# A change to a kernel

A Trainium2 kernel in raw Bass. Each change is traced through the code before it is run; then its result is given, and at the end why.

## The inputs

From the reference program:

~~~python
kernel_name = 'mk_gnn_preln_d1_gnn_r8_573406'
_drawn_inputs = setup_inputs
def setup_inputs(seed: int=0):
    np.random.seed(seed)
    _w = jnp.asarray
    def _rec_inputs():
        import jax
        import jax.numpy as jnp
        _gk = jax.random.key(seed)
        x = -0.000202 + 1 * jax.random.normal(jax.random.fold_in(_gk, 1), (6250, 128), jnp.float32)
        src = jax.random.randint(jax.random.fold_in(_gk, 2), (200000,), 0, 6250, jnp.int32)
        dst = jnp.minimum((6250 * jax.random.uniform(jax.random.fold_in(_gk, 3), (200000,)) ** 2.0).astype(jnp.int32), 49999)
        _o = jnp.argsort(dst, stable=True)
        src = src[_o]
        dst = dst[_o]
        edge_attr_128 = -5.16925e-05 + 1.00005 * jax.random.normal(jax.random.fold_in(_gk, 12), (200000, 128), jnp.float32)
        return (x, src, dst, edge_attr_128)
    x, src, dst, edge_attr_128 = _rec_inputs()
    def _L0_gnn_setup():
        import jax, jax.numpy as jnp
        import numpy as np
        C = 128
        N_NODES = 6250
        N_EDGES = 100000
        BN_EPS = 1e-05
        def batchnorm(h, w, b):
            mu = jnp.mean(h, axis=0)
            var = jnp.mean((h - mu) ** 2, axis=0)
            return (h - mu) * jax.lax.rsqrt(var + BN_EPS) * w + b
        key = jax.random.key(seed)
        ks = jax.random.split(key, 10)
        lim1 = 1.0 / np.sqrt(2 * C)
        lim2 = 1.0 / np.sqrt(2 * C)
        return {'x': jax.random.normal(ks[0], (N_NODES, C), dtype=jnp.float32), 'edge_index': jax.random.randint(ks[1], (2, N_EDGES), 0, N_NODES), 'edge_attr': jax.random.normal(ks[2], (N_EDGES, C), dtype=jnp.float32), 'u': jax.random.normal(ks[3], (256, C), dtype=jnp.float32), 'batch': jax.random.randint(ks[4], (N_NODES,), 0, 256), 'w1': jax.random.uniform(ks[5], (C, 2 * C), jnp.float32, -lim1, lim1), 'b1': jax.random.uniform(ks[6], (C,), jnp.float32, -lim1, lim1), 'bn1_w': jnp.ones((C,), jnp.float32), 'bn1_b': jnp.zeros((C,), jnp.float32), 'w2': jax.random.uniform(ks[7], (C, 2 * C), jnp.float32, -lim2, lim2), 'b2': jax.random.uniform(ks[8], (C,), jnp.float32, -lim2, lim2), 'bn2_w': jnp.ones((C,), jnp.float32), 'bn2_b': jnp.zeros((C,), jnp.float32)}
    _L0_gnn_all = _L0_gnn_setup()
    _L0_gnn_in = {k: v for k, v in _L0_gnn_all.items() if k in ('u', 'w1', 'b1', 'bn1_w', 'bn1_b', 'w2', 'b2', 'bn2_w', 'bn2_b')}
    del _L0_gnn_all
    return {'x': x, 'src': src, 'dst': dst, 'edge_attr_128': edge_attr_128, 'L0_gnn_u': _L0_gnn_in['u'], 'L0_gnn_w1': _L0_gnn_in['w1'], 'L0_gnn_b1': _L0_gnn_in['b1'], 'L0_gnn_bn1_w': _L0_gnn_in['bn1_w'], 'L0_gnn_bn1_b': _L0_gnn_in['bn1_b'], 'L0_gnn_w2': _L0_gnn_in['w2'], 'L0_gnn_b2': _L0_gnn_in['b2'], 'L0_gnn_bn2_w': _L0_gnn_in['bn2_w'], 'L0_gnn_bn2_b': _L0_gnn_in['bn2_b']}
def setup_inputs(seed=0):
    import zlib
    import numpy as np
    out = dict(_drawn_inputs(seed))
    spreads = {'L0_gnn_bn1_w': (1.0, 0.586),
     'L0_gnn_bn1_b': (0.0, 0.8),
     'L0_gnn_bn2_w': (1.0, 0.2),
     'L0_gnn_bn2_b': (0.0, 0.1)}
    factors = {'L0_gnn_b1': 8.0, 'L0_gnn_b2': 8.0}
    for name, (base, spread) in spreads.items():
        noise = np.random.default_rng([zlib.crc32(name.encode()), seed]).standard_normal(out[name].shape)
        drawn = base * np.exp(spread * noise) if base else spread * noise
        out[name] = jnp.asarray(drawn.astype(out[name].dtype))
    for name, factor in factors.items():
        out[name] = (out[name] * factor).astype(out[name].dtype)
    return out
~~~

## The kernel

This version passes the check below. Parts that the changes do not touch are left out, as marked.

~~~python
from contextlib import ExitStack
import concourse.bass as bass
from concourse import mybir
F32 = mybir.dt.float32
BF16 = mybir.dt.bfloat16
I32 = mybir.dt.int32
U32 = mybir.dt.uint32
ALU = mybir.AluOpType
ACT = mybir.ActivationFunctionType
AX_X = mybir.AxisListType.X
ds = bass.ds
P = 128
K = 4
GE = P * K
U = 12
H = 3
CU = U // H
EB = 6
NPS = 3
PU = U // 2
WIN = 48
HALF = 64
BANK = 512
LN_EPS = 1e-5
BN_EPS = 1e-5
LT = 7
def wait(eng, sem, value):
    if isinstance(value, int) and value <= 0:
        return
    eng.wait_ge(sem, value)
def norm(it, s, unroll):
    return it + s // unroll, s % unroll
def exists(it):
    return not (isinstance(it, int) and it < 0)
def gnn_kernel(nc, x, src, dst, edge_attr, w1, b1, bn1_w, bn1_b, w2, b2, bn2_w, bn2_b, out):
    N, C = x.shape
    E = edge_attr.shape[0]
    assert C == P
    NT = -(-N // P)
    NP = NT * P
    N_LAST = N - (NT - 1) * P
    LTURNS = NT // LT
    assert LTURNS * LT == NT
    FULL = E // GE
    TURNS = FULL // U
    SHORT = FULL - TURNS * U
    assert TURNS >= 3 and SHORT == EB and FULL % H == 0
    TAIL_ROWS = (E - FULL * GE) // K
    assert 0 < TAIL_ROWS < P and FULL * GE + TAIL_ROWS * K == E
    GROUPS = FULL + 1
    BLK = -(-GROUPS // P)
    B_ROWS = FULL - (BLK - 1) * P
    TAIL_E = TAIL_ROWS * K
    TAIL = (TURNS, SHORT)
    CHUNKS = FULL // H
    SWIN = BANK
    NWIN = -(-N // SWIN)
    TABLE = max(NWIN * SWIN, N + WIN)
    PARTS = TURNS - 1
    COLS = -(-N // PARTS)
    assert PARTS <= P and PARTS * COLS <= TABLE and 2 * GE + 2 * COLS <= GROUPS * K
    CH = BANK
    CHF = N // CH
# ... lines 64 to 66 left out
    CH_TAIL = N - CHF * CH
    assert CH_TAIL <= P
    p_dram = nc.dram_tensor("p_table", [NP, C], F32, kind="Internal").ap()
    z_dram = nc.dram_tensor("z_edges", [CHUNKS + 1, P, H * GE], F32, kind="Internal").ap()
    cnt_dram = nc.dram_tensor("counts", [PARTS * COLS], F32, kind="Internal").ap()
    inv_dram = nc.dram_tensor("inverse_counts", [PARTS * COLS], F32, kind="Internal").ap()
    base_dram = nc.dram_tensor("base_row_dram", [BLK * P], I32, kind="Internal").ap()
    with ExitStack() as ctx:
        def sb(name, shape, dt=F32):
            return ctx.enter_context(nc.sbuf_tensor(name, shape, dt))
        def sem(name):
            return ctx.enter_context(nc.semaphore(name))
        ps = ctx.enter_context(nc.psum_tensor("ps", [P, 8, BANK], F32))
# ... lines 80 to 99 left out
        IB = BLK * GE
# ... lines 101 to 235 left out
        def count(it, s):
            return it * U + s
# ... lines 238 to 242 left out
        def uses(it, s, depth):
            return it * (U // depth) + s // depth
        def edge_turns(eng, turn):
            turn(0, U)
            with eng.Fori(1, TURNS) as it:
                turn(it, U)
            turn(TURNS, SHORT)
        def node_turns(eng, turn, first=0, last=LTURNS):
            turn(first)
            with eng.Fori(first + 1, last) as it:
                turn(it)
        def load_indices(eng, raw_idx, ids, landed):
            b0 = (BLK - 1) * P * GE
            eng.dma_start(raw_idx[:, 0:BLK - 1, :], ids[0:b0].rearrange("(j g e) -> g j e", g=P, e=GE)).then_inc(landed, 16)
            eng.dma_start(raw_idx[0:B_ROWS, BLK - 1, :], ids[b0:FULL * GE].rearrange("(g e) -> g e", e=GE)).then_inc(landed, 16)
            eng.dma_start(raw_idx[B_ROWS:B_ROWS + 1, BLK - 1, 0:TAIL_E],
                          ids[FULL * GE:E].rearrange("(g e) -> g e", g=1)).then_inc(landed, 16)
            eng.dma_start(raw_idx[B_ROWS:B_ROWS + 1, BLK - 1, TAIL_E:GE],
                          ids[FULL * GE:FULL * GE + GE - TAIL_E].rearrange("(g e) -> g e", g=1)).then_inc(landed, 16)
        def node_chunks(eng, step):
            for s in range(U3):
                step(0, s, CH)
            with eng.Fori(1, TURNS3) as it:
                for s in range(U3):
                    step(it, s, CH)
            step(TURNS3, 0, CH_TAIL)
        block = ctx.enter_context(nc.Block())
        @block.sync
        def _(sp):
            def load_x(t0, t1, landed):
                sp.dma_start(x_sb[:, t0:t1, :], x[t0 * P:t1 * P, :].rearrange("(t p) c -> p t c", p=P)).then_inc(landed, 16)
# ... lines 274 to 286 left out
            def turn_a(it):
                sp.wait_ge(p_added, it + 1)
                sp.dma_start(p_view[:, ds(it, 1), :, :].rearrange("p n t c -> p (n t) c"),
                             p_st.rearrange("p (t c) -> p t c", c=C)).then_inc(p_out, 16)
# ... lines 291 to 293 left out
            def load_edges(it, c):
                n = count(it, c * H)
                half = c % 2
                wait(sp, e_turned, n - EB + H)
                sp.dma_start(e_buf[:, half * H:(half + 1) * H, :], e_full[:, ds(n, H), :]).then_inc(e_in[half], 16)
            def store_z(it, c):
                half = c % 2
                wait(sp, z_saved, count(it, c * H + H))
                sp.dma_start(z_dram[ds(it * CU + c, 1), :, :].rearrange("n p f -> (n p) f"),
                             z_buf[:, half * H:(half + 1) * H, :].rearrange("p a b -> p (a b)")).then_inc(z_out[half], 16)
            def turn_b(it, groups, base_step=False):
                for c in range(groups // H):
                    load_edges(it, c)
                    if base_step and c == 1:
                        sp.wait_ge(base_ready, 1)
                        sp.dma_start(base_dram.rearrange("(j g) -> g j", g=P), base_i[:, :], allow_slow_non_contiguous=True).then_inc(base_out, 16)
                        sp.wait_ge(base_out, 16)
                        sp.dma_start(base_row[:, :], base_dram.rearrange("(o g) -> o g", o=1)).then_inc(base_in, 16)
                    before, slot = norm(it, c - 2, CU)
                    if exists(before):
                        store_z(before, slot)
            turn_b(0, U, base_step=True)
            with sp.Fori(1, TURNS) as it:
                turn_b(it, U)
            turn_b(TURNS, SHORT)
            n_tail = FULL // H % CU
            sp.wait_ge(e_turned, FULL - H)
            sp.dma_start(e_buf[0:TAIL_ROWS, 0, :], e_tail).then_inc(e_in[0], 16)
            for c in range(n_tail - 2, n_tail):
                store_z(TURNS, c)
            sp.wait_ge(z_saved, GROUPS)
            sp.dma_start(z_dram[CHUNKS, :, 0:TAIL_E], z_buf[:, 0, 0:TAIL_E]).then_inc(z_out[0], 16)
            sp.wait_ge(e_turned, GROUPS)
            for landed in z_out:
                sp.wait_ge(landed, 16 * U)
            def all_z_stored():
                sp.wait_ge(z_out[0], 16 * (CHUNKS // 2 + 1))
                sp.wait_ge(z_out[1], 16 * (CHUNKS // 2))
            def load_z(it, c):
                if isinstance(it, int) and it == 0 and c == 2:
                    all_z_stored()
                    sp.wait_ge(z_counted, GROUPS)
                wait(sp, elu_ready, (it - 1) * PU + -(-(c * H + H) // 2))
                sp.dma_start(zi_buf[:, c * H:(c + 1) * H, :].rearrange("p a b -> p (a b)"),
                             z_dram[ds(it * CU + c, 1), :, :].rearrange("n p f -> (n p) f")).then_inc(z_in[c], 16)
            def invert_counts():
                sp.dma_start(cnt_dram.rearrange("(o n) -> o n", o=1), agg[0:1, 1, 0:PARTS * COLS]).then_inc(cnt_out, 16)
                sp.wait_ge(cnt_out, 16)
                sp.dma_start(cnt_part, cnt_dram.rearrange("(p n) -> p n", p=PARTS)).then_inc(cnt_in, 16)
                sp.wait_ge(cnt_step, 3)
                sp.dma_start(inv_dram.rearrange("(p n) -> p n", p=PARTS), inv_part).then_inc(inv_out, 16)
            def take_inverse(n):
                sp.dma_start(agg[:, 1, ds(n * COLS, COLS)], inv_dram[ds(n * COLS, COLS)].partition_broadcast(P)).then_inc(inv_in, 16)
            def turn_c(it, groups):
                for c in range(groups // H):
                    load_z(it, c)
                    if not isinstance(it, int) and c == 0:
                        sp.wait_ge(inv_out, 16)
                        take_inverse(it - 1)
                if isinstance(it, int) and it == 0:
                    sp.wait_ge(cnt_added, GROUPS + 1)
                    invert_counts()
            sp.wait_ge(flag_ready, 1)
            wide = sp.value_load(flag[0:1, 0:1], min_val=0, max_val=N)
            with sp.If(wide < WIN):
                edge_turns(sp, turn_c)
                sp.wait_ge(elu_ready, (TURNS - 1) * PU + -(-(SHORT + 1) // 2))
                sp.dma_start(zi_buf[:, SHORT, 0:TAIL_E], z_dram[CHUNKS, :, 0:TAIL_E]).then_inc(z_in[SHORT // H], 16)
            with sp.Else():
                all_z_stored()
                sp.wait_ge(z_counted, GROUPS)
                with sp.Fori(0, CHUNKS) as n:
                    for s in range(H):
                        sp.wait_ge(slow_elu, n * H + s + 1)
                        sp.dma_start(e_buf[:, 0, :], z_dram[ds(n, 1), :, s * GE:(s + 1) * GE].rearrange("n p f -> (n p) f")).then_inc(slow_in, 16)
                sp.wait_ge(slow_elu, FULL + 1)
                sp.dma_start(e_buf[:, 0, 0:TAIL_E], z_dram[CHUNKS, :, 0:TAIL_E]).then_inc(slow_in, 16)
                sp.wait_ge(slow_added, GROUPS * NWIN + 1)
                invert_counts()
                sp.wait_ge(inv_out, 16)
                with sp.Fori(0, PARTS) as n:
                    take_inverse(n)
            def store_res(it, s):
                wait(sp, res_ready, it * U3 + s + 1)
                sp.dma_start(out_full[:, ds(it * U3 + s, 1), :, :].rearrange("p n t c -> p (n t) c"),
                             res_buf[:, s, :].rearrange("p (t c) -> p t c", c=C)).then_inc(res_out[s], 16)
            with sp.Fori(0, TURNS3) as it:
                for s in range(U3):
                    store_res(it, s)
            sp.wait_ge(res_ready, CHF + 1)
            sp.dma_start(out[CHF * CH:N, :], res_buf[0:CH_TAIL, 0, 0:C]).then_inc(res_out[0], 16)
            sp.wait_ge(res_out[0], 16 * (TURNS3 + 1))
            for s in range(1, U3):
                sp.wait_ge(res_out[s], 16 * TURNS3)
        @block.gpsimd
        def _(pool):
            pool.memset(src_raw[:, BLK - 1, :], 0).then_inc(idx_cleared, 1)
            pool.memset(dst_raw[:, BLK - 1, :], 0).then_inc(idx_cleared, 1)
            pool.memset(x_sb[:, NT - 1, :], 0.0).then_inc(x_cleared, 1)
            pool.memset(ident[:, :], 0.0).then_inc(ident_zero, 1)
            pool.memset(ones_bf[:, :], 1.0).then_inc(consts_ready, 1)
            for const, value in ((minus_half, -0.5), (minus_one, -1.0), (ln_eps, LN_EPS)):
                pool.memset(const[:, :], value).then_inc(consts_ready, 1)
            pool.iota(iota[:, :], [[1, SWIN]], base=0, channel_multiplier=0,
                      allow_small_or_imprecise_dtypes=True).then_inc(consts_ready, 1)
            pool.wait_ge(ident_zero, 1)
            pool.affine_select(out=ident[:, :], in_=ident[:, :], compare_op=ALU.not_equal, fill=1.0,
                               base=0, pattern=[[-1, P]], channel_multiplier=1).then_inc(consts_ready, 1)
            pool.wait_ge(consts_ready, 6)
            for i in range(LTURNS):
                tiles = slice(i * LT, (i + 1) * LT)
                pool.wait_ge(ln_step, (i + 1) * LT)
                pool.tensor_tensor(rstd[:, tiles], ln_mv[:, tiles, 1], ln_eps[:, :], ALU.add).then_inc(ln_root, 1)
                pool.wait_ge(ln_root, 3 * i + 1)
                pool.tensor_tensor(rstd[:, tiles], rstd[:, tiles], minus_half[:, :], ALU.pow).then_inc(ln_root, 1)
                pool.wait_ge(ln_root, 3 * i + 2)
                pool.tensor_tensor(ln_bias[:, tiles], ln_mv[:, tiles, 0], rstd[:, tiles], ALU.mult).then_inc(ln_root, 1)
                pool.wait_ge(ln_root, 3 * i + 3)
                pool.tensor_tensor(ln_bias[:, tiles], ln_bias[:, tiles], minus_one[:, :], ALU.mult).then_inc(ln_ready, 1)
            def take_indices(it, c, n):
                for s in range(c * H, c * H + H):
                    wait(pool, g_in[s], 16 * K * it)
                pool.tensor_copy(idx_now[:, c * H:c * H + n, :], src_idx[:, ds(count(it, c * H), n), :]).then_inc(idx_copied, 1)
            def gather(s, rows):
                for k in range(K):
                    pool.indirect_dma_start(
                        out=g_buf[0:rows, s, k * C:(k + 1) * C], out_offset=None,
                        in_=p_dram[:, :],
                        in_offset=bass.IndirectOffsetOnAxis(ap=idx_now[0:rows, s, k:k + 1].bitcast(U32), axis=0),
                    ).then_inc(g_in[s], 16)
            def turn_b(it, groups):
                for c in range(groups // H):
                    pool.wait_ge(idx_copied, it * CU + c + 1)
                    wait(pool, z_ready, count(it - 1, c * H + H))
                    if isinstance(it, int) and it == 0 and c == 1:
                        pool.wait_ge(idx_kept, BLK)
                    if isinstance(it, int) and it == TURNS and c == groups // H - 1:
                        take_indices(TURNS, c + 1, 1)
                    else:
                        take_indices(*norm(it, c + 1, CU), H)
                    for s in range(c * H, c * H + H):
                        gather(s, P)
            pool.wait_ge(idx_kept, 1)
            take_indices(0, 0, H)
            pool.wait_ge(p_out, 16 * LTURNS)
            edge_turns(pool, turn_b)
            pool.wait_ge(idx_copied, CHUNKS + 1)
            pool.wait_ge(z_ready, count(TURNS - 1, SHORT + 1))
            gather(SHORT, TAIL_ROWS)
            pool.wait_ge(bn_step, 1)
            pool.tensor_scalar(bn_k[:, 0:1], bn_mv[:, 1:2], BN_EPS, None, ALU.add).then_inc(bn_root, 1)
            pool.wait_ge(bn_root, 1)
            pool.tensor_tensor(bn_k[:, 0:1], bn_k[:, 0:1], minus_half[:, 0:1], ALU.pow).then_inc(bn_root, 1)
            def line(it, q, groups, cols):
                m = it * PU + q
                for c in sorted({2 * q // H, (2 * q + groups - 1) // H}):
                    pool.wait_ge(z_in[c], 16 * (it + 1))
                wait(pool, elu_turned, m - NPS + 1)
            def line_now(it, q, groups, cols):
                f = q % NPS * 2
                pool.tensor_scalar(f_buf[:, f:f + 2, :].rearrange("p a b -> p (a b)")[:, 0:cols],
                                   zi_buf[:, 2 * q:2 * q + 2, :].rearrange("p a b -> p (a b)")[:, 0:cols],
                                   bn_k[:, 1:2], bn_k[:, 4:5], ALU.mult, ALU.add).then_inc(lin_ready, 1)
            def add_window(it, s):
                n = count(it, s)
                base = pool.value_load(base_row[0:1, ds(n, 1)], min_val=0, max_val=N - 1)
                wait(pool, win_copied, it * PU + s // 2 + 1)
                wait(pool, win_added, n)
                table = agg[:, 0, ds(base, WIN)]
                pool.tensor_tensor(table, table, win_sum[:, s // 2 % 2, s % 2, :], ALU.add).then_inc(win_added, 1)
            def turn_c(it, groups):
                for q in range(groups // 2):
                    after, slot = norm(it, q + 2, PU)
                    following = (after, slot, 2, 2 * GE)
                    if isinstance(it, int) and it == TURNS and slot == SHORT // 2:
                        following = (TURNS, slot, 1, TAIL_E)
                    ends = isinstance(it, int) and it == TURNS and slot > SHORT // 2
                    if not ends:
                        line(*following)
                    for s in range(2 * q - 6, 2 * q - 4):
                        before, slot = norm(it, s, U)
                        if exists(before):
                            add_window(before, slot)
                    if not ends:
                        line_now(*following)
            pool.wait_ge(flag_ready, 1)
            pool.wait_ge(base_in, 16)
            pool.wait_ge(bn1_ready, 1)
            wide = pool.value_load(flag[0:1, 0:1], min_val=0, max_val=N)
            with pool.If(wide < WIN):
                pool.wait_ge(z_ready, GROUPS)
                for q in range(2):
                    line(0, q, 2, 2 * GE)
                    line_now(0, q, 2, 2 * GE)
                edge_turns(pool, turn_c)
                for s in range(SHORT + 1):
                    add_window(*norm(TURNS, s, U))
                pool.wait_ge(win_added, GROUPS)
            with pool.Else():
                pool.wait_ge(slow_added, GROUPS * NWIN + 1)
            pool.wait_ge(inv_in, 16 * PARTS)
            def ratio(it, s, cols):
                n = it * U3 + s
                cs = ds(n * CH, cols)
                wait(pool, mean_ready, n - U3 + 1)
                pool.tensor_tensor(ratio_buf[:, s, 0:cols], agg[:, 0, cs], agg[:, 1, cs], ALU.mult).then_inc(ratio_ready, 1)
            node_chunks(pool, ratio)
            pool.wait_ge(bn_step, 6)
            pool.tensor_scalar(bn2_k[:, 0:1], bn2_mv[:, 1:2], BN_EPS, None, ALU.add).then_inc(bn_root, 1)
            pool.wait_ge(bn_root, 3)
            pool.tensor_tensor(bn2_k[:, 0:1], bn2_k[:, 0:1], minus_half[:, 0:1], ALU.pow).then_inc(bn_root, 1)
        @block.tensor
        def _(pe):
            pe.wait_ge(consts_ready, 6)
            pe.wait_ge(w_in, 32)
            for i, w in enumerate((w1_sb, w2_sb)):
                for j in range(2):
                    last = pe.transpose(ps[:, 6, (2 * i + j) * C:(2 * i + j + 1) * C], w[:, j * C:(j + 1) * C], ident[:, :])
            last.then_inc(w_turned, 1)
            def turn_indices(what, ready, value, first):
                pe.wait_ge(ready, value)
                for n in range(first, first + BLK):
                    if n >= 2:
                        pe.wait_ge(idx_kept, n - 1)
                    for k in range(K):
                        last = pe.transpose(ps[:, 7 - n % 2, k * P:(k + 1) * P], what[:, n - first, k:GE:K], ident[:, :])
                    last.then_inc(idx_turned, 1)
            tr_bank = ps[:, 0:2, :].rearrange("p a b -> p (a b)")
            p_bank = ps[:, 2:4, :].rearrange("p a b -> p (a b)")
            pe.wait_ge(wT_ready, 2)
            def turn_a(it):
                wait(pe, hT_copied, it)
                for t in range(LT):
                    pe.wait_ge(h_ready, it * LT + t + 1)
                    last = pe.transpose(tr_bank[:, t * P:(t + 1) * P], h_st[:, t * P:(t + 1) * P], ident[:, :])
                last.then_inc(h_turned, 1)
                pe.wait_ge(hT_copied, it + 1)
                wait(pe, p_added, it)
                for t in range(LT):
                    last = pe.matmul(p_bank[:, t * P:(t + 1) * P], hT_st[:, t * P:(t + 1) * P], wT[:, 0, :], start=True, stop=True)
                last.then_inc(p_product, 1)
            node_turns(pe, turn_a)
            turn_indices(src_f, idx_float, 1, 0)
            turn_indices(rel_f, rel_ready, BLK, BLK)
            turn_indices(dst_f, rel_ready, BLK, 2 * BLK)
            pe.wait_ge(span_step, 2)
            pe.wait_ge(idx_kept, 3 * BLK)
            pe.transpose(ps[0:1, 6, 0:P], dspan1[:, 0:1], ident[:, :]).then_inc(span_turned, 1)
            pe.wait_ge(p_added, LTURNS)
            pe.wait_ge(flag_ready, 1)
            def turn_edges(it, s, rows):
                n = count(it, s)
                if s % H == 0:
                    pe.wait_ge(e_in[s // H % 2], 16 * (uses(it, s, EB) + 1))
                wait(pe, eT_ready, n - NPS + 1)
                for k in range(K):
                    last = pe.transpose(edge_bank[s % NPS][:, k * rows:(k + 1) * rows],
                                        e_buf[0:rows, s % EB, k * C:(k + 1) * C], ident[0:rows, 0:rows])
                last.then_inc(e_turned, 1)
            def product(it, s, rows):
                n = count(it, s)
                bank = z_bank[s % NPS]
                pe.wait_ge(eT_ready, n + 1)
                wait(pe, z_saved, n - NPS + 1)
                pe.matmul(bank[:, 0:K * rows], wT[:, 1, :], t_buf[:, s % NPS, 0:K * rows], start=True, stop=False)
                pe.wait_ge(g_in[s], 16 * K * (it + 1))
                for k in range(K):
                    last = pe.matmul(bank[:, k * rows:(k + 1) * rows], g_buf[0:rows, s, k * C:(k + 1) * C],
                                     ident[0:rows, 0:rows], start=False, stop=(k == K - 1))
                last.then_inc(z_ready, 1)
            def window_counts(it, s, rows):
                n = count(it, s)
                pe.wait_ge(cnt_hot, n + 1)
                wait(pe, cnt_added, n)
                for k in range(K):
                    last = pe.matmul(win_bank[s % 2][:, 0:WIN], ones_bf[0:rows, :], hot_bf[0:rows, s % NPS, k, :],
                                     start=(k == 0), stop=(k == K - 1))
                last.then_inc(cnt_ready, 1)
            def turn_b(it, groups):
                for s in range(groups):
                    if isinstance(it, int) and it == TURNS and s == groups - 1:
                        turn_edges(*TAIL, TAIL_ROWS)
                    else:
                        turn_edges(*norm(it, s + 1, U), P)
                    window_counts(it, s, P)
                    product(it, s, P)
            turn_edges(0, 0, P)
            edge_turns(pe, turn_b)
            window_counts(*TAIL, TAIL_ROWS)
            product(*TAIL, TAIL_ROWS)
            pe.wait_ge(z_saved, GROUPS)
            pe.wait_ge(cnt_added, GROUPS + 1)
            pair_bank = [ps[:, 2 * b:2 * b + 2, :] for b in range(2)]
            def turn_elu(it, q, groups, rows):
                m = it * PU + q
                f = q % NPS * 2
                pe.wait_ge(elu_ready, m + 1)
                wait(pe, elu_edges, m - 2 + 1)
                for g in range(groups):
                    for k in range(K):
                        last = pe.transpose(pair_bank[q % 2][0:rows, g, k * C:(k + 1) * C],
                                            f_buf[:, f + g, k * rows:(k + 1) * rows], ident[:, :])
                last.then_inc(elu_turned, 1)
            def windows(it, q, groups, rows):
                m = it * PU + q
                pe.wait_ge(elu_edges, m + 1)
                pe.wait_ge(hot_ready, m + 1)
                wait(pe, rows_copied, m - 2 + 1)
                for k in range(K):
                    for g in range(groups):
                        last = pe.matmul(ps[g * HALF:(g + 1) * HALF, 4 + q % 2, 0:C], one_hot[0:rows, q % NPS, g, k, :],
                                         m_buf[0:rows, q % NPS * 2 + g, k * C:(k + 1) * C],
                                         start=(k == 0), stop=(k == K - 1), tile_position=(0, g * HALF))
                last.then_inc(win_ready, 1)
            def turn_windows(it, q, groups):
                m = it * PU + q
                used = groups * HALF
                pe.wait_ge(rows_copied, m + 1)
                wait(pe, win_copied, m - 2 + 1)
                pe.transpose(ps[:, 6 + q % 2, 0:used], win_rows[0:used, q % 2, :], ident[0:used, 0:used]).then_inc(win_turned, 1)
            def turn_c(it, groups):
                for q in range(groups // 2):
                    turn_elu(it, q, 2, P)
                    before, slot = norm(it, q - 2, PU)
                    if exists(before):
                        turn_windows(before, slot, 2)
                    before, slot = norm(it, q - 1, PU)
                    if exists(before):
                        windows(before, slot, 2, P)
            pe.wait_ge(flag_ready, 1)
            wide = pe.value_load(flag[0:1, 0:1], min_val=0, max_val=N)
            with pe.If(wide < WIN):
                edge_turns(pe, turn_c)
                turn_elu(TURNS, SHORT // 2, 1, TAIL_ROWS)
                turn_windows(TURNS, SHORT // 2 - 2, 2)
                windows(TURNS, SHORT // 2 - 1, 2, P)
                windows(TURNS, SHORT // 2, 1, TAIL_ROWS)
                turn_windows(TURNS, SHORT // 2 - 1, 2)
                turn_windows(TURNS, SHORT // 2, 1)
            with pe.Else():
                def slow_group(n, rows):
                    pe.wait_ge(slow_elu, n + 2)
                    for k in range(K):
                        last = pe.transpose(edge_bank[0][0:rows, k * C:(k + 1) * C],
                                            z_buf[:, 0, k * rows:(k + 1) * rows], ident[:, :])
                    last.then_inc(slow_turned, 1)
                    with pe.Fori(0, NWIN) as w:
                        pe.wait_ge(slow_edges, n + 1)
                        step = n * NWIN + w
                        pe.wait_ge(slow_hot, step + 1)
                        pe.wait_ge(slow_added, step + 1)
                        hot = z_buf[0:rows, 2:2 + K, :]
                        for k in range(K):
                            pe.matmul(win_bank[0][:, :], g_buf[0:rows, 0, k * C:(k + 1) * C], hot[:, k, :],
                                      start=(k == 0), stop=(k == K - 1))
                        for k in range(K):
# ... lines 650 to 655 left out
            def node_product(it, s, cols):
                n = it * U3 + s
                pe.wait_ge(mean_ready, n + 1)
                wait(pe, y_kept, n - U3 + 1)
                cs = ds(n * CH, cols)
                pe.matmul(y_bank[s][:, 0:cols], wT[:, 2, :], hT[:, cs], start=True, stop=False)
                pe.matmul(y_bank[s][:, 0:cols], wT[:, 3, :], t_buf[:, s, 0:cols], start=False, stop=True).then_inc(y_ready, 1)
            def turn_nodes(it, s, cols):
                n = it * U3 + s
                pe.wait_ge(yelu_ready, n + 1)
                wait(pe, res_ready, n - U3 + 1)
                for t in range(-(-cols // P)):
                    rows = min(P, cols - t * P)
                    last = pe.transpose(turn_bank[s][0:rows, t * C:(t + 1) * C], node_buf[:, s, t * P:t * P + rows], ident[:, :])
                last.then_inc(yelu_turned, 1)
# ... lines 671 to 673 left out
        def _(act):
# ... lines 675 to 677 left out
            def keep_indices(kept, first):
                for n in range(first, first + BLK):
                    j = n - first
                    act.wait_ge(idx_turned, n + 1)
                    size = min(P, GROUPS - j * P)
                    act.activation(kept[:, j * P:j * P + size, :].rearrange("p g k -> p k g"),
                                   ps[:, 7 - n % 2, :].rearrange("p (k g) -> p k g", k=K)[:, :, 0:size], ACT.Copy).then_inc(idx_kept, 1)
            tr_bank = ps[:, 0:2, :].rearrange("p a b -> p (a b)")
            def rectify(it):
                act.wait_ge(ln_ready, it + 1)
                wait(act, h_turned, it)
                for t in range(LT):
                    act.activation(h_st[:, t * P:(t + 1) * P], x_sb[:, ds(it * LT + t, 1), :].rearrange("p n c -> p (n c)"),
                                   ACT.Relu, bias=ln_bias[:, ds(it * LT + t, 1)], scale=rstd[:, ds(it * LT + t, 1)]).then_inc(h_ready, 1)
            def copy_hT(it):
                act.wait_ge(h_turned, it + 1)
                wait(act, p_product, it)
                wait(act, hT_saved, it)
                act.activation(hT_st, tr_bank[:, 0:LT * P], ACT.Copy).then_inc(hT_copied, 1)
            def turn_a(it):
                rectify(it)
                copy_hT(it)
# ... lines 700 to 703 left out
            def keep_eT(it, s, rows):
                n = count(it, s)
                act.wait_ge(e_turned, n + 1)
                wait(act, z_ready, n - NPS + 1)
                act.activation(t_buf[:, s % NPS, 0:K * rows], edge_bank[s % NPS][:, 0:K * rows], ACT.Copy).then_inc(eT_ready, 1)
            def keep_z(it, s, rows):
                n = count(it, s)
                act.wait_ge(z_ready, n + 1)
                if s % H == 0:
                    wait(act, z_out[s // H % 2], 16 * uses(it, s, EB))
                wait(act, z_counted, n - EB + 1)
                act.activation(z_buf[:, s % EB, 0:K * rows], z_bank[s % NPS][:, 0:K * rows], ACT.Copy).then_inc(z_saved, 1)
            def turn_b(it, groups):
                for s in range(groups):
                    keep_eT(it, s, P)
                    before, slot = norm(it, s - 1, U)
                    if exists(before):
                        keep_z(before, slot, P)
            edge_turns(act, turn_b)
            keep_eT(*TAIL, TAIL_ROWS)
            keep_z(TURNS, SHORT - 1, P)
            keep_z(*TAIL, TAIL_ROWS)
            def exponent(it, q, groups, cols):
                m = it * PU + q
                for c in sorted({2 * q // H, (2 * q + groups - 1) // H}):
                    act.wait_ge(z_in[c], 16 * (it + 1))
                wait(act, elu_ready, m - NPS + 1)
                act.activation(x_buf[q % NPS][:, 0:cols],
                               zi_buf[:, 2 * q:2 * q + 2, :].rearrange("p a b -> p (a b)")[:, 0:cols], ACT.Exp,
                               bias=bn_k[:, 3:4], scale=bn_k[:, 1:2]).then_inc(exp_ready, 1)
            def keep_elu(it, q, groups, rows):
                m = it * PU + q
                act.wait_ge(elu_turned, m + 1)
                wait(act, win_ready, m - NPS + 1)
                f = q % NPS * 2
                b = q % 2 * 2
                act.activation(m_buf[0:rows, f:f + groups, :], ps[0:rows, b:b + groups, :], ACT.Copy).then_inc(elu_edges, 1)
            def turn_c(it, groups):
                for q in range(groups // 2):
                    if isinstance(it, int) and it == TURNS and q == SHORT // 2 - 1:
                        exponent(TURNS, SHORT // 2, 1, TAIL_E)
                    else:
                        exponent(*norm(it, q + 1, PU), 2, 2 * GE)
                    before, slot = norm(it, q - 1, PU)
                    if exists(before):
                        keep_elu(before, slot, 2, P)
            act.wait_ge(flag_ready, 1)
            wide = act.value_load(flag[0:1, 0:1], min_val=0, max_val=N)
# ... lines 752 to 759 left out
                def slow_group(n, rows):
                    act.wait_ge(slow_in, 16 * (n + 1))
                    act.activation(t_buf[:, 0, 0:K * rows], e_buf[:, 0, 0:K * rows], ACT.Exp,
                                   bias=bn_k[:, 3:4], scale=bn_k[:, 1:2]).then_inc(slow_exp, 1)
                    act.wait_ge(slow_turned, n + 2)
                    act.wait_ge(slow_win, n * NWIN + 1)
                    act.activation(g_buf[0:rows, 0, :], edge_bank[0][0:rows, :], ACT.Copy).then_inc(slow_edges, 1)
# ... lines 767 to 769 left out
            def keep_y(it, s, cols):
                n = it * U3 + s
                act.wait_ge(y_ready, n + 1)
                act.activation(hT[:, ds(n * CH, cols)], y_bank[s][:, 0:cols], ACT.Identity, bias=vecs[:, 2:3]).then_inc(y_kept, 1)
            def node_exponent(it, s, cols):
                n = it * U3 + s
                wait(act, yelu_turned, n - U3 + 1)
                act.activation(t_buf[:, s, 0:cols], hT[:, ds(n * CH, cols)], ACT.Exp,
                               bias=bn2_k[:, 3:4], scale=bn2_k[:, 1:2]).then_inc(yexp_ready, 1)
                act.activation(node_buf[:, s, 0:cols], hT[:, ds(n * CH, cols)], ACT.Identity,
                               bias=bn2_k[:, 4:5], scale=bn2_k[:, 1:2]).then_inc(ylin_ready, 1)
# ... lines 781 to 784 left out
        def _(dve):
            p_bank = ps[:, 2:4, :].rearrange("p a b -> p (a b)")
            def layer_statistics(it):
                for t in range(it * LT, it * LT + LT):
                    dve.bn_stats(ln_st[:, t, :], x_sb[:, t, :])
                dve.drain()
                for t in range(it * LT, it * LT + LT):
                    dve.bn_aggr(ln_mv[:, t, :], ln_st[:, t, :]).then_inc(ln_step, 1)
            def node_table(it):
                dve.wait_ge(hT_copied, it + 1)
                dve.tensor_copy(hT[:, ds(it * LT * P, LT * P)], hT_st).then_inc(hT_saved, 1)
                dve.wait_ge(p_product, it + 1)
                wait(dve, p_out, 16 * it)
                dve.tensor_tensor(p_st.rearrange("p (t c) -> p t c", c=C), p_bank[:, 0:LT * P].rearrange("p (t c) -> p t c", c=C),
                                  b1_rows[:, :].unsqueeze(1).to_broadcast([P, LT, C]), ALU.add).then_inc(p_added, 1)
# ... lines 800 to 804 left out
            AHEAD = 3
# ... lines 806 to 839 left out
            def statistics(it, s, rows):
                n = count(it, s)
                dve.wait_ge(z_saved, n + 1)
                dve.bn_stats(stats[:, ds(n, 1), :].rearrange("p n f -> p (n f)"), z_buf[:, s % EB, 0:K * rows]).then_inc(z_counted, 1)
            def hot(matrix, n, groups, rows):
                return dve.tensor_tensor(
                    matrix,
                    rel_dst[0:rows, ds(n, groups), :].rearrange("p n k -> p (n k)").unsqueeze(2).to_broadcast([rows, groups * K, WIN]),
                    iota[0:rows, 0:WIN].unsqueeze(1).to_broadcast([rows, groups * K, WIN]),
                    ALU.is_equal)
            def count_hot(it, s, rows):
                n = count(it, s)
                wait(dve, cnt_ready, n - NPS + 1)
                hot(hot_bf[0:rows, s % NPS, :, :], n, 1, rows).then_inc(cnt_hot, 1)
            def add_counts(it, s):
                n = count(it, s)
                base = dve.value_load(base_row[0:1, ds(n, 1)], min_val=0, max_val=N - 1)
                dve.wait_ge(cnt_ready, n + 1)
                dve.wait_ge(cnt_added, n + 1)
                table = agg[:, 1, ds(base, WIN)]
                dve.tensor_tensor(table, table, win_bank[s % 2][:, 0:WIN], ALU.add).then_inc(cnt_added, 1)
            def turn_b(it, groups):
                for s in range(groups):
                    count_hot(it, s, P)
                    before, slot = norm(it, s - 1, U)
                    if exists(before):
                        add_counts(before, slot)
                        statistics(before, slot, P)
            edge_turns(dve, turn_b)
            count_hot(*TAIL, TAIL_ROWS)
            add_counts(TURNS, SHORT - 1)
            statistics(TURNS, SHORT - 1, P)
            add_counts(*TAIL)
            statistics(*TAIL, TAIL_ROWS)
            def bn_constants(mv, k, weight, bias, first, root):
                dve.wait_ge(bn_root, root)
                dve.tensor_tensor(k[:, 1:2], k[:, 0:1], weight, ALU.mult).then_inc(bn_step, 1)
                dve.wait_ge(bn_step, first + 1)
                dve.tensor_tensor(k[:, 2:3], mv[:, 0:1], k[:, 1:2], ALU.mult).then_inc(bn_step, 1)
                dve.wait_ge(bn_step, first + 2)
                dve.tensor_tensor(k[:, 3:4], bias, k[:, 2:3], ALU.subtract).then_inc(bn_step, 1)
                dve.wait_ge(bn_step, first + 3)
                dve.tensor_scalar(k[:, 4:5], k[:, 3:4], 1.0, None, ALU.add).then_inc(bn_step, 1)
                dve.wait_ge(bn_step, first + 4)
            dve.wait_ge(z_counted, GROUPS)
            dve.bn_aggr(bn_mv[:, :], stats[:, :, :].rearrange("p n f -> p (n f)")).then_inc(bn_step, 1)
            bn_constants(bn_mv, bn_k, vecs[:, 0:1], vecs[:, 1:2], 1, 2)
            dve.engine_nop().then_inc(bn1_ready, 1)
            def elu(it, q, cols):
                m = it * PU + q
                f = q % NPS * 2
                line = f_buf[:, f:f + 2, :].rearrange("p a b -> p (a b)")[:, 0:cols]
                dve.wait_ge(lin_ready, m + 1)
                dve.wait_ge(exp_ready, m + 1)
                dve.scalar_tensor_tensor(out=line, in0=x_buf[q % NPS][:, 0:cols],
                                         scalar=1.0, in1=line, op0=ALU.min, op1=ALU.max).then_inc(elu_ready, 1)
            def sum_hot(it, q, groups, rows):
                m = it * PU + q
                wait(dve, win_ready, m - NPS + 1)
                hot(one_hot[0:rows, q % NPS, 0:groups, :, 0:WIN].rearrange("p g k w -> p (g k) w"),
                    count(it, 2 * q), groups, rows).then_inc(hot_ready, 1)
            def copy_rows(it, q, groups):
                m = it * PU + q
                used = groups * HALF
                dve.wait_ge(win_ready, m + 1)
                wait(dve, win_turned, m - 2 + 1)
                dve.tensor_copy(win_rows[0:used, q % 2, :], ps[0:used, 4 + q % 2, 0:C]).then_inc(rows_copied, 1)
            def copy_windows(it, q, groups):
                m = it * PU + q
                dve.wait_ge(win_turned, m + 1)
                wait(dve, win_added, 2 * (m - 1))
                dve.tensor_copy(win_sum[:, q % 2, 0:groups, :],
                                ps[:, 6 + q % 2, 0:groups * HALF].rearrange("p (g w) -> p g w", w=HALF)[:, :, 0:WIN]).then_inc(win_copied, 1)
            def invert_counts():
                dve.wait_ge(cnt_in, 16)
                dve.tensor_scalar(inv_part, cnt_part, 1.0, None, ALU.max).then_inc(cnt_step, 1)
                dve.wait_ge(cnt_step, 1)
                dve.reciprocal(inv_part, inv_part).then_inc(cnt_step, 1)
                dve.wait_ge(cnt_step, 2)
                dve.scalar_tensor_tensor(out=inv_part, in0=cnt_part, scalar=1.0, in1=inv_part, op0=ALU.min, op1=ALU.mult).then_inc(cnt_step, 1)
            def turn_c(it, groups):
                for q in range(groups // 2):
                    elu(it, q, 2 * GE)
                    if isinstance(it, int) and it == 0 and q == 2:
                        invert_counts()
                    sum_hot(it, q, 2, P)
                    before, slot = norm(it, q - 2, PU)
                    if exists(before):
                        copy_rows(before, slot, 2)
                    before, slot = norm(it, q - 3, PU)
                    if exists(before):
                        copy_windows(before, slot, 2)
            wide = dve.value_load(flag[0:1, 0:1], min_val=0, max_val=N)
            with dve.If(wide < WIN):
                edge_turns(dve, turn_c)
                elu(TURNS, SHORT // 2, TAIL_E)
                sum_hot(TURNS, SHORT // 2, 1, TAIL_ROWS)
                copy_rows(TURNS, SHORT // 2 - 2, 2)
                copy_windows(TURNS, SHORT // 2 - 3, 2)
                copy_rows(TURNS, SHORT // 2 - 1, 2)
                copy_windows(TURNS, SHORT // 2 - 2, 2)
                copy_rows(TURNS, SHORT // 2, 1)
                copy_windows(TURNS, SHORT // 2 - 1, 2)
                copy_windows(TURNS, SHORT // 2, 1)
            with dve.Else():
                for ahead in (slow_elu, slow_turned, slow_win):
                    dve.engine_nop().then_inc(ahead, 1)
                dve.wait_ge(cnt_added, GROUPS + 1)
                dve.memset(agg[:, 1, :], 0.0).then_inc(slow_added, 1)
                dve.wait_ge(slow_added, 1)
                def slow_group(n, rows):
                    line = z_buf[:, 0, 0:K * rows]
                    now = one_hot[:, 0, 0, 0, 0:K]
                    dve.wait_ge(slow_in, 16 * (n + 1))
                    dve.wait_ge(slow_turned, n + 1)
                    dve.tensor_scalar(line, e_buf[:, 0, 0:K * rows], bn_k[:, 1:2], bn_k[:, 4:5], ALU.mult, ALU.add).then_inc(slow_lin, 1)
                    dve.wait_ge(slow_lin, n + 1)
                    dve.wait_ge(slow_exp, n + 1)
                    dve.scalar_tensor_tensor(out=line, in0=t_buf[:, 0, 0:K * rows], scalar=1.0, in1=line,
                                             op0=ALU.min, op1=ALU.max).then_inc(slow_elu, 1)
                    dve.tensor_copy(now, abs_dst[:, ds(n, 1), :].rearrange("p n k -> p (n k)")).then_inc(slow_dst, 1)
                    with dve.Fori(0, NWIN) as w:
                        step = n * NWIN + w
                        dve.wait_ge(slow_dst, n * (NWIN + 1) + w + 1)
                        dve.wait_ge(slow_win, step + 1)
                        for k in range(K):
                            last = dve.tensor_scalar(z_buf[:, 2 + k, :], iota[:, :], now[:, k:k + 1], None, ALU.is_equal)
                        last.then_inc(slow_hot, 1)
                        dve.wait_ge(slow_hot, step + 1)
                        dve.tensor_scalar(now, now, float(SWIN), None, ALU.subtract).then_inc(slow_dst, 1)
                        dve.wait_ge(slow_win, step + 2)
                        table = agg[:, :, ds(w * SWIN, SWIN)]
                        dve.tensor_tensor(table, table, ps[:, 6:8, :], ALU.add).then_inc(slow_added, 1)
                        dve.wait_ge(slow_added, step + 2)
                with dve.Fori(0, FULL) as n:
                    slow_group(n, P)
                slow_group(FULL, TAIL_ROWS)
                invert_counts()
            def mean(it, s, cols):
                n = it * U3 + s
                dve.wait_ge(ratio_ready, n + 1)
                wait(dve, y_ready, n - U3 + 1)
                dve.scalar_tensor_tensor(out=t_buf[:, s, 0:cols], in0=agg[:, 1, ds(n * CH, cols)], scalar=0.0,
                                         in1=ratio_buf[:, s, 0:cols], op0=ALU.is_gt, op1=ALU.subtract).then_inc(mean_ready, 1)
            def node_statistics(it, s, cols):
                n = it * U3 + s
                dve.wait_ge(y_kept, n + 1)
                dve.bn_stats(stats2[:, ds(n, 1), :].rearrange("p n f -> p (n f)"), hT[:, ds(n * CH, cols)]).then_inc(y_counted, 1)
            def node_elu(it, s, cols):
                n = it * U3 + s
                line = node_buf[:, s, 0:cols]
                dve.wait_ge(ylin_ready, n + 1)
                dve.wait_ge(yexp_ready, n + 1)
                dve.scalar_tensor_tensor(out=line, in0=t_buf[:, s, 0:cols], scalar=1.0, in1=line,
                                         op0=ALU.min, op1=ALU.max).then_inc(yelu_ready, 1)
            def residual(it, s, cols):
                n = it * U3 + s
                tiles = -(-cols // P)
                rows = min(P, cols)
                dve.wait_ge(yelu_turned, n + 1)
                wait(dve, res_out[s], 16 * it)
                dve.scalar_tensor_tensor(out=res_buf[0:rows, s, 0:tiles * C], in0=turn_bank[s][0:rows, 0:tiles * C], scalar=-1.0,
                                         in1=x_sb[0:rows, ds(n * (CH // P), tiles), :].rearrange("p t c -> p (t c)"),
                                         op0=ALU.add, op1=ALU.add).then_inc(res_ready, 1)
            LAG = 2
            for first, second in ((mean, node_statistics), (node_elu, residual)):
                def turn_nodes(it, chunks, cols):
                    for s in range(chunks):
                        first(it, s, cols)
                        before, slot = norm(it, s - LAG, U3)
                        if exists(before):
                            second(before, slot, CH)
                turn_nodes(0, U3, CH)
                with dve.Fori(1, TURNS3) as it:
                    turn_nodes(it, U3, CH)
                turn_nodes(TURNS3, 1, CH_TAIL)
                second(TURNS3 - 1, U3 - 1, CH)
                second(TURNS3, 0, CH_TAIL)
                if first is mean:
                    dve.wait_ge(y_counted, CHF + 1)
                    dve.bn_aggr(bn2_mv[:, :], stats2[:, :, :].rearrange("p n f -> p (n f)")).then_inc(bn_step, 1)
                    bn_constants(bn2_mv, bn2_k, vecs[:, 3:4], vecs[:, 4:5], 6, 4)
                    dve.engine_nop().then_inc(bn2_ready, 1)
_INS = ["x", "src", "dst", "edge_attr_128", "L0_gnn_w1", "L0_gnn_b1", "L0_gnn_bn1_w", "L0_gnn_bn1_b",
        "L0_gnn_w2", "L0_gnn_b2", "L0_gnn_bn2_w", "L0_gnn_bn2_b"]
def kernel(**inputs):
    import numpy as _np
    import concourse.bacc as _bacc
    from concourse import mybir as _mybir
    from concourse.bass_utils import run_bass_kernel_spmd as _run
    nc = _bacc.Bacc("TRN2", target_bir_lowering=False, num_devices=1)
    arrays, args = {}, []
    for name in _INS:
        a = _np.ascontiguousarray(inputs[name])
        arrays[f"in_{name}"] = a
        args.append(nc.dram_tensor(f"in_{name}", a.shape, _mybir.dt.from_np(a.dtype), kind="ExternalInput").ap())
    shape = inputs["x"].shape
    args.append(nc.dram_tensor("out_0", shape, _mybir.dt.float32, kind="ExternalOutput").ap())
    gnn_kernel(nc, *args)
    r = _run(nc, [arrays], core_ids=[0])
    return r.results[0]["out_0"]
~~~

## The check

Each version is built for the chip and then run in the instruction-level simulator with its race detector on. The run must end, and the outputs must be finite and agree with the reference within bounds. A version can fail by a data race, a semaphore race, a deadlock, NaN or inf, wrong values, a read of memory that it has not written, or a refusal by the build. The simulator fills memory that was never written with NaN and refuses most reads of bytes that still belong to an earlier tile.

## Change 1, to the kernel above

~~~diff
--- before.py
+++ after.py
@@ -461,6 +461,7 @@
                 wait(pool, win_added, n)
                 table = agg[:, 0, ds(base, WIN)]
                 pool.tensor_tensor(table, table, win_sum[:, s // 2 % 2, s % 2, :], ALU.add).then_inc(win_added, 1)
+            LAG = 3
             def turn_c(it, groups):
                 for q in range(groups // 2):
                     after, slot = norm(it, q + 2, PU)
@@ -470,12 +471,13 @@
                     ends = isinstance(it, int) and it == TURNS and slot > SHORT // 2
                     if not ends:
                         line(*following)
-                    for s in range(2 * q - 6, 2 * q - 4):
-                        before, slot = norm(it, s, U)
-                        if exists(before):
-                            add_window(before, slot)
+                    before, slot = norm(it, 2 * q - 2 * LAG, U)
+                    if exists(before):
+                        add_window(before, slot)
                     if not ends:
                         line_now(*following)
+                    if exists(before):
+                        add_window(before, slot + 1)
             pool.wait_ge(flag_ready, 1)
             pool.wait_ge(base_in, 16)
             pool.wait_ge(bn1_ready, 1)
@@ -486,7 +488,7 @@
                     line(0, q, 2, 2 * GE)
                     line_now(0, q, 2, 2 * GE)
                 edge_turns(pool, turn_c)
-                for s in range(SHORT + 1):
+                for s in range(SHORT - 2 * LAG, SHORT + 1):
                     add_window(*norm(TURNS, s, U))
                 pool.wait_ge(win_added, GROUPS)
             with pool.Else():
@@ -1001,7 +1003,7 @@
                 dve.scalar_tensor_tensor(out=res_buf[0:rows, s, 0:tiles * C], in0=turn_bank[s][0:rows, 0:tiles * C], scalar=-1.0,
                                          in1=x_sb[0:rows, ds(n * (CH // P), tiles), :].rearrange("p t c -> p (t c)"),
                                          op0=ALU.add, op1=ALU.add).then_inc(res_ready, 1)
-            LAG = 2
+            LAG = 3
             for first, second in ((mean, node_statistics), (node_elu, residual)):
                 def turn_nodes(it, chunks, cols):
                     for s in range(chunks):
~~~

### Trace

1. The hunks, in diff order.
 - Pool, before `turn_c`: a new Python constant `LAG = 3`, local to the Pool function.
 - Pool `turn_c`: the two-trip loop over `range(2 * q - 6, 2 * q - 4)` becomes one `norm` call. `add_window(before, slot)` stays before `line_now`, and `add_window(before, slot + 1)` moves after it. This touches `agg[:, 0]`, `win_sum`, `win_added`, `win_copied`, `f_buf` and `lin_ready`.
 - Pool tail: `range(SHORT + 1)` becomes `range(SHORT - 2 * LAG, SHORT + 1)`.
 - DVE node phase: `LAG = 2` becomes `LAG = 3`. This touches the order of `node_statistics` and `residual`, hence `stats2`, `y_counted`, `res_buf` and `res_ready`.

2. Sizes. E = 200000 and GE = 512, so FULL = 390. TURNS = 32, SHORT = 390 - 384 = 6, GROUPS = 391, PU = 6. The tail has 320 edges, so TAIL_ROWS = 80. N = 6250 and CH = 512 give CHF = 12 and CH_TAIL = 106. `U3` and `TURNS3` are in left-out lines; their product must be CHF, since `store_res` writes chunk `it * U3 + s` and the tail goes to rows `CHF * CH`.

3. Pool names. Does the new `LAG` collide with the DVE one? Each is assigned inside its own engine function, so each is a separate local. In `turn_c`, `slot` is reassigned after `following` and `ends` have been computed, so neither changes. `before` is assigned on every trip before either `exists(before)`.

4. Pool indices. 2q - 6 takes -6, -4, -2, 0, 2, 4 for q = 0..5.
 - At it = 0: q = 0..2 give before = -1, skipped; q = 3..5 give slots 0, 2, 4.
 - At it = 1: q = 0 gives (0, 6), q = 2 gives (0, 10), q = 3 gives (1, 0). slot is always even, so slot + 1 ≤ 11 stays in the same turn.
 - At it = 32, three trips: slots 6, 8, 10 of turn 31, each with its successor.
 - The tail range is 6 - 6 = 0 to 6, the same seven groups as before.
 Total is 384 + 7 = 391, matching `pool.wait_ge(win_added, GROUPS)`.

5. Pool ordering of the table adds. Can the moved second add read `agg[:, 0]` before the first has landed? Consecutive GpSimd instructions do not order the cores or completions, so a wait is needed. `wait(pool, win_added, n)` is inside `add_window`; for the second group n is one larger, so it requires the first add's increment. The next trip's first add requires both. The table chain remains ordered.

6. `line_now` between the two adds. It writes `f_buf` slot q % 3 and reads `zi_buf`. Its waits are in `line`, which still precedes: `z_in[c]` and `elu_turned` ≥ m - 2. Nothing in the adds touches `f_buf` or `zi_buf`, so moving `line_now` ahead of one add exposes no bytes.

7. Can the delay of the second add close a cycle? Reuse of `win_sum` waits in DVE: `wait(dve, win_added, 2 * (m - 1))`, needing both adds of pair m - 2. Pool makes those on its trip m + 1. Before the first add that trip waits on `line` for pair m + 3, that is `elu_turned` ≥ m + 1, exactly as earlier. The second add now follows only `line_now`, which waits on nothing itself. `win_copied` for the second add has the same value as for the first (s // 2 equal). So the second add is held by no new wait, and the `lin_ready` increment comes earlier rather than later. The edge phase holds.

8. DVE `LAG = 3`. Lines: `first(it, s, cols)`, then `before, slot = norm(it, s - LAG, U3)`, then `if exists(before): second(before, slot, CH)`. In flat chunk numbers n = it * U3 + s, each call of `first` for n is followed by `second` for n - LAG when that is not negative. `norm` keeps this flat number whatever U3 is, so the missing U3 does not matter (a symbolic `it` starts at 1, and `exists` returns True for it; with U3 = 3 all such numbers are ≥ 0).

9. Do the drain lines still match? After the loops: `turn_nodes(TURNS3, 1, CH_TAIL)`, then `second(TURNS3 - 1, U3 - 1, CH)`, then `second(TURNS3, 0, CH_TAIL)`.
 - With LAG = 2: `first` runs for n = 0..12, so `second` runs for 0..10; the drain adds 11 and 12. Thirteen in all.
 - With LAG = 3: `second` runs for n - 3 = 0..9; the drain adds 11 and 12. Chunk 10 is never visited. Twelve in all.
 For U3 = 3 and TURNS3 = 4, the last `turn_nodes` gives norm(4, -3, 3) = (3, 0), chunk 9; the drain does (3, 2) and (4, 0), and (3, 1) is missing.

10. What meets the gap first? In the first pass `second` is `node_statistics`, which does `.then_inc(y_counted, 1)`. This is the only printed increment of `y_counted`. The following line is `dve.wait_ge(y_counted, CHF + 1)`, that is 13. The count stops at 12, so DVE waits for ever.

11. Does anything fail before it? `mean` waits on `ratio_ready` ≥ n + 1 and `y_ready` ≥ n - U3 + 1. `ratio` waits on `mean_ready`, `node_product` on `mean_ready` and `y_kept`, and `keep_y` on `y_ready`. None depends on `y_counted`, so all 13 means and products complete. `node_statistics` for a later issue still waits `y_kept` ≥ n + 1 and reads its own `hT` chunk, which `keep_y` writes once in this phase. The unwritten `stats2` slot for chunk 10 would be read by `bn_aggr`, but that instruction sits behind the wait and is never issued.

12. Consequences elsewhere. Pool stops at `pool.wait_ge(bn_step, 6)`, because the sixth `bn_step` increment is that `bn_aggr`. SP stops at `store_res`, waiting on `res_ready`. The second pass would also skip `residual` of chunk 10, but is not reached.

13. Neither branch of `flag` avoids this: the node loops come after both the If and the Else. The fault is certain on every schedule, and the Pool hunks bring nothing that is met earlier. The forecast is a hang, with DVE held at `y_counted` 12 of 13.

Verdict before the run: it deadlocks (chance of passing: 2 in 100).

### Result

The version deadlocked.

~~~text
DeadlockException: Deadlock detected!
simulate(): machine quiescent with 53 timeline(s) still parked — deadlock:
  core 0 I-1745: parked on SemWait { wait: SyncWait { sync_type: semaphore, id: 156, ant_name: Some("bn_step"), wait_mode: sem_ge_imm, wait_value: Some(6), wait_reg: None }, receive_overhead_ns: 35 }
  core 0 I-3114: parked on SemWait { wait: SyncWait { sync_type: semaphore, id: 202, ant_name: Some("yelu_ready"), wait_mode: sem_ge_imm, wait_value: Some(1), wait_reg: None }, receive_overhead_ns: 29 }
~~~

## Trying a fix

Steps 9 to 12 found this. The printed waits are Pool's `bn_step` 6 and PE's `yelu_ready` 1, both downstream of DVE's `y_counted` wait; only two of 53 are shown. The drain serves both passes, so it must supply chunk 10 once and keep `LAG = 3`.

~~~diff
--- before.py
+++ after.py
@@ -1016,4 +1016,5 @@
                     turn_nodes(it, U3, CH)
                 turn_nodes(TURNS3, 1, CH_TAIL)
+                second(TURNS3 - 1, U3 - 2, CH)
                 second(TURNS3 - 1, U3 - 1, CH)
                 second(TURNS3, 0, CH_TAIL)
~~~

The drain now visits chunks 10, 11 and 12, so `y_counted` and later `res_ready` reach 13. In the second pass, the newly reached risk, `node_elu` of n needs transposes through n - 3, which need residuals through n - 6; DVE has issued them through n - 4. PE's transpose of n waits for residual n - `U3`; DVE issues residual n - 3 just after that `node_elu`. No cycle remains; left-out lines carry the small doubt. Chance of passing: 95 in 100.

The patched version passed the check.

The run confirms that the added drain line lets the node phase end; the patched version was not run on a chip. It cures the fault and gives up nothing: `LAG = 3` and the Pool hunks stay. A drain loop over the last `LAG` chunks would do too. The forecast's "through n - 3" and "n - 6" guess `U3 = 3`, which no printed line gives.

## Why change 1 failed

The rule comes from the code: the drain after the loops must run `second` once for every chunk that the loops' lag leaves over. Before the change, `LAG = 2` matched the two hand-written drain calls, and that agreement alone kept the count whole.

A chip would hang too: by the code the increment does not exist (not run on a chip).

The trace in hindsight. Steps 9 and 10 decided it, and they hold: twelve `second` calls against a wait for 13. Step 12 fits the message.

The values of `U3` and `TURNS3` lie in left-out lines. Step 8 leaned on `U3 = 3` to keep chunk numbers non-negative, and step 9 used it as an example; the skipped chunk 10 does not depend on it. The count of twelve does: with `U3` below 3, the first trip of the `Fori` would also call `second` for a negative chunk, so the words "does not matter" in step 8 are too strong. The pass of the patched version, which keeps the Pool edits, bears out steps 4 to 7 in the simulator only, and only if the run took the `wide < WIN` branch, whose flag is set in left-out lines.

To carry over. When a change alters the lag of a software-pipelined loop, recount the calls the loop makes plus those of the hand-written drain, check that together they take each chunk once, and compare the total with any semaphore value waited for afterwards.
